# A change to a kernel

A Trainium2 kernel in raw Bass. Each change is traced through the code before it is run; then its result is given, and at the end why.

## The inputs

From the reference program:

~~~python
kernel_name = 'mk_flamingo_gated_d4_seqx_r8_ae3f27'
~~~

The reference program's inputs, by name, type and shape:

~~~text
x: float32 [32, 128, 128]
ctx_1024: float32 [32, 128, 128]
g_xattn: float32 [4]
g_ffn: float32 [4]
L0_xattn_Wq: float32 [128, 128]
L0_xattn_bq: float32 [128]
L0_xattn_Wk: float32 [128, 128]
L0_xattn_bk: float32 [128]
L0_xattn_Wv: float32 [128, 128]
L0_xattn_bv: float32 [128]
L0_xattn_Wo: float32 [128, 128]
L0_xattn_bo: float32 [128]
L0_ffn_gate_w: float32 [16, 128]
L0_ffn_w_gate: float32 [16, 128, 64]
L0_ffn_w_up: float32 [16, 128, 64]
L0_ffn_w_down: float32 [16, 64, 128]
L0_ffn_sw_gate: float32 [128, 64]
L0_ffn_sw_up: float32 [128, 64]
L0_ffn_sw_down: float32 [64, 128]
L1_xattn_hW: float32 [128, 128]
L1_xattn_hb: float32 [128]
L1_xattn_cW: float32 [128, 128]
L1_xattn_cb: float32 [128]
L1_xattn_qW: float32 [128, 128]
L1_xattn_qb: float32 [128]
L1_xattn_kW: float32 [128, 128]
L1_xattn_kb: float32 [128]
L1_xattn_vW: float32 [128, 128]
L1_xattn_vb: float32 [128]
L1_xattn_oW: float32 [128, 128]
L1_xattn_ob: float32 [128]
L1_ffn_w1: float32 [512, 128]
L1_ffn_b1: float32 [512]
L1_ffn_w2: float32 [128, 512]
L1_ffn_b2: float32 [128]
L2_xattn_Wq: float32 [128, 128]
L2_xattn_bq: float32 [128]
L2_xattn_Wk: float32 [128, 128]
L2_xattn_bk: float32 [128]
L2_xattn_Wv: float32 [128, 128]
L2_xattn_bv: float32 [128]
L2_xattn_Wo: float32 [128, 128]
L2_xattn_bo: float32 [128]
L2_ffn_W_r: float32 [128, 128]
L2_ffn_W_k: float32 [128, 128]
L2_ffn_W_v: float32 [128, 128]
L2_ffn_mu_r: float32 [128]
L2_ffn_mu_k: float32 [128]
L3_xattn_Wq: float32 [128, 128]
L3_xattn_Wk: float32 [128, 128]
L3_xattn_Wv: float32 [128, 128]
L3_xattn_Wp: float32 [128, 128]
L3_xattn_bp: float32 [128]
L3_ffn_w_freq_real: float32 [128, 128]
L3_ffn_w_freq_imag: float32 [128, 128]
L3_ffn_bias: float32 [128]
~~~

## The kernel

This version passes the check below. Parts that the changes do not touch are left out, as marked.

~~~python
from contextlib import ExitStack
import concourse.bass as bass
from concourse import mybir
F32 = mybir.dt.float32
BF16 = mybir.dt.bfloat16
ALU = mybir.AluOpType
ACT = mybir.ActivationFunctionType
AX = mybir.AxisListType
MAX_OVER_PARTITIONS = bass.bass_isa.ReduceOp.max
B = 32
T = 128
D = 128
LN_EPS = 1e-5
ATT_BUFS = 4
GB = 4
GROUPS = B // GB
GT = GB * T
class Slot:
    def __init__(self, loop, fixed, total=B, bufs=ATT_BUFS):
        self.loop, self.fixed, self.total, self.bufs = loop, fixed, total, bufs
# ... lines 21 to 32 left out
def run_slots(eng, step, lags, peel, total=B, bufs=ATT_BUFS):
    for it in range(peel):
        step(Slot(None, it, total, bufs))
    with eng.Fori(0, (total - peel) // bufs) as i:
# ... lines 37 to 40 left out
def reach(eng, sem, value):
    if not isinstance(value, int) or value > 0:
        eng.wait_ge(sem, value)
def reach_carried(eng, sem, value, scratch):
    reach(eng, sem, value)
# ... lines 46 to 61 stand in the diff
            self.inv_ready = ctx.enter_context(nc.semaphore(f"{tag}_inv_ready"))
    def mean(self, b):
        return self.mv[:, b, 0:1]
    def scale(self, b):
        return self.rstd[:, b:b + 1]
    def row_stats(self, dve, n):
        for j in range(GB):
# ... lines 69 to 113 stand in the diff
    SCALE = 8.0 ** -0.5
    BUFS = 4
    Q_PARTS = (0, 0, 1, 0, 2, 1)
    K_PARTS = (0, 1, 0, 2, 0, 1)
    READS = 16 * 2 * len(Q_PARTS)
    S_LAG, NEG_LAG, E_LAG, PV_LAG, T_LAG, OUT_LAG = 6, 7, 8, 9, 10, 11
    V_LAG, Y_LAG = 4, 12
    STEPS = B + OUT_LAG
    def __init__(self, nc, ctx, tag, g, banks, x, norm, tg, ctx_t, w, biases, scratch, after=None):
        def sb(name, shape, dt=F32):
            return ctx.enter_context(nc.sbuf_tensor(f"{tag}_{name}", shape, dt))
        def sem(name):
            return ctx.enter_context(nc.semaphore(f"{tag}_{name}"))
        H, DK, PAIRS = self.H, self.DK, self.PAIRS
        self.g, self.x, self.norm, self.tg, self.ctx_t, self.w = g, x, norm, tg, ctx_t, w
        self.biases, self.scratch, self.after = biases, scratch, after
        self.parts_t = [sb(f"parts_t{i}", [128, 2, PAIRS, GT], BF16) for i in range(3)]
# ... lines 131 to 137 left out
        self.rowmax = [sb(f"rowmax{i}", [T, 2, PAIRS]) for i in range(self.BUFS)]
        self.maxrest = [sb(f"maxrest{i}", [T, 2, PAIRS]) for i in range(self.BUFS)]
# ... lines 140 to 146 left out
        self.zeros = sb("zeros", [128, 2, PAIRS])
        self.ctx_in = [sem(f"ctx_in{i}") for i in range(3)]
        self.part_in = [sem(f"part_in{i}") for i in range(3)]
        self.xn_ready, self.xt_made, self.xn_taken = sem("xn_ready"), sem("xt_made"), sem("xn_taken")
        self.q_made, self.q_high, self.q_rest, self.q_step, self.q_cut, self.q_written = (
            sem(f"q_{k}") for k in ("made", "high", "rest", "step", "cut", "written"))
# ... lines 153 to 159 stand in the diff
        self.e_ready, self.probs_ready, self.pv_done = sem("e_ready"), sem("probs_ready"), sem("pv_done")
        self.out_h_ready, self.o2_ready, self.rden_ready, self.out_n_ready = (
            sem(k) for k in ("out_h_ready", "o2_ready", "rden_ready", "out_n_ready"))
        self.out_turned, self.out_t_ready, self.y_made, self.x_ready = (
            sem(k) for k in ("out_turned", "out_t_ready", "y_made", "x_ready"))
        self.ps_s = banks["s"].rearrange("p (a j t) -> p a j t", a=2, j=4)
        self.ps_e = banks["e"].rearrange("p (a j t) -> p a j t", a=2, j=4)
        self.ps_o, self.ps_n, self.ps_a, self.ps_y = (banks[k].rearrange("p (b t) -> p b t", b=GB) for k in "onay")
        self.flat_a = banks["a"]
        self.o2 = self.ps_n[:, 0:2].rearrange("t c (x r) -> t (c x) r", r=16)
        self.ps_neg = self.ps_n[:, 2].rearrange("p (u c) -> p u c", u=2)[:, 0].bitcast(BF16)
    def group(self, s, u, lag=0):
        n = (s - u - lag) // GB
# ... lines 173 to 189 stand in the diff
            eng.memset(self.v_aug[i][:], 0.0).then_inc(self.v_clear, 1)
            eng.wait_ge(self.v_clear, 3 * i + 1)
            eng.memset(pairs[:, :, 8:16], 1.0).then_inc(self.v_clear, 1)
            eng.memset(pairs[:, :, 56:64], 1.0).then_inc(self.v_clear, 1)
    def clear_maxima(self, eng):
        for i in range(self.BUFS):
            eng.memset(self.negmax[i][:], 0.0).then_inc(self.neg_clear, 1)
        eng.memset(self.zeros[:], 0.0).then_inc(self.neg_clear, 1)
    def context(self, sp, n):
        reach(sp, self.v_made, n - 2)
        sp.dma_start(self.ctx_b[n % 3][:], self.ctx_t[GB * n:GB * n + GB].rearrange("b d t -> d b t"))\
          .then_inc(self.ctx_in[n % 3], 16)
    def spread(self, sp, n, side, order):
# ... lines 203 to 216 stand in the diff
            self.spread(sp, n, 0, self.Q_PARTS)
            if n + 2 < GROUPS:
# ... lines 219 to 225 left out
    def cut_q(self, pool, n):
        parts = self.q_parts[n % 2]
        pool.wait_ge(self.q_rest, n + 1)
# ... lines 229 to 231 left out
    def gpsimd(self, pool, s):
        n = self.batch(s, self.NEG_LAG)
        if n is not None:
            neg, m, r = self.negmax[n % self.BUFS], self.rowmax[n % self.BUFS], self.maxrest[n % self.BUFS]
            if n == 0:
                pool.wait_ge(self.neg_clear, self.BUFS + 1)
# ... lines 238 to 248 left out
        n = self.group(s, 1)
        if n is not None:
            self.cut_k(pool, n)
        n = self.group(s, 2)
        if n is not None:
# ... lines 254 to 265 stand in the diff
            if half == 0:
                reach(dve, self.negmax_ready, n - self.BUFS + 1)
            dve.tensor_reduce(self.rowmax[n % self.BUFS][:, :, 4 * half:4 * half + 4], self.ps_s, AX.X,
# ... lines 269 to 273 left out
        if n is not None:
# ... lines 275 to 278 left out
            dve.tensor_tensor(self.out_n[n % 2][:], self.o2[:, :, 0:self.DK],
                              self.rden[:].unsqueeze(2).to_broadcast([T, self.H, self.DK]),
# ... lines 281 to 291 left out
        if n is not None:
            dve.wait_ge(self.q_high, n + 1)
            reach(dve, self.q_cut, n)
            dve.scalar_tensor_tensor(self.q_left[:], self.flat_a, self.w["bq"], self.q_parts[n % 2][:, 0],
                                     ALU.add, ALU.subtract).then_inc(self.q_rest, 1)
        n = self.group(s, 2, self.Y_LAG)
        if n is not None:
            rows = self.x[:, GB * n:GB * n + GB, :]
            dve.wait_ge(self.y_made, n + 1)
            dve.scalar_tensor_tensor(rows, self.ps_y, self.tg, rows, ALU.mult, ALU.add).then_inc(self.x_ready, 1)
# ... lines 302 to 307 left out
    def scalar(self, act, s):
        def exponentials(n, half):
            act.wait_ge(self.e_ready, 2 * n + half + 1)
            reach(act, self.pv_done, 2 * n + half - 1)
            act.activation(self.probs[half][:], self.ps_e, ACT.Exp, scale=self.SCALE).then_inc(self.probs_ready, 1)
        n = self.batch(s, self.T_LAG)
        if n is not None:
            act.wait_ge(self.pv_done, 2 * n + 2)
            reach(act, self.o2_ready, n - 1)
            act.activation(self.out_h[n % 2][:], self.ps_o[:, 0:2], ACT.Copy).then_inc(self.out_h_ready, 1)
        n = self.batch(s, self.E_LAG)
        if n is not None:
            act.wait_ge(self.neg_turned, n + 1)
            reach(act, self.e_ready, 2 * n - 2)
            act.activation(self.negmax_t[n % 2][:], self.ps_neg, ACT.Copy).then_inc(self.neg_taken, 1)
# ... lines 323 to 326 left out
        if n is not None:
            act.wait_ge(self.xt_made, n + 1)
            reach(act, self.q_made, n)
            act.activation(self.xn_t[:], self.flat_a, ACT.Copy).then_inc(self.xn_taken, 1)
# ... lines 331 to 357 left out
    def tensor(self, pe, s):
# ... lines 359 to 371 left out
        def shifted(n, half):
            j4 = n % GB
            pt, neg, pick = self.parts_t[n // GB % 3], self.negmax_t[n % 2], g["pick"]
# ... lines 375 to 471 left out
class Front:
    def __init__(self, nc, ctx, tag, g, x, mean, rstd):
        self.x, self.mean, self.rstd, self.ident = x, mean, rstd, g["ident"]
        self.rows = [ctx.enter_context(nc.sbuf_tensor(f"{tag}_rows{i}", [T, GB, D], F32)) for i in range(2)]
        self.ps = ctx.enter_context(nc.psum_tensor(f"{tag}_ps_rows", [D, GB, T], F32))
        self.rows_ready = ctx.enter_context(nc.semaphore(f"{tag}_rows_ready"))
        self.turned = ctx.enter_context(nc.semaphore(f"{tag}_rows_turned"))
        self.taken = ctx.enter_context(nc.semaphore(f"{tag}_rows_taken"))
    def normalise(self, dve, it):
        if it.live(0):
            n, b = it.batch(0), it.buf(0)
            reach(dve, self.turned, n - 1)
            for j in range(GB):
                last = dve.tensor_scalar(self.rows[b][:, j], self.x[:, n * GB + j, :],
                                         self.mean[:, bass.ds(n * GB + j, 1)], self.rstd[:, bass.ds(n * GB + j, 1)],
                                         ALU.subtract, ALU.mult)
            last.then_inc(self.rows_ready, 1)
# ... lines 489 to 496 left out
class Experts:
    E, HID, TILES = 16, 64, 9
    K = GROUPS * TILES
    DOWN_LAG = 2
    ROUTE = 6
    def __init__(self, nc, ctx, tag, g, banks, x, norm, tg, w, gate_t, sd, scratch, before, after=None):
        def sb(name, shape, dt=F32):
            return ctx.enter_context(nc.sbuf_tensor(f"{tag}_{name}", shape, dt, side="right"))
        def sem(name):
            return ctx.enter_context(nc.semaphore(f"{tag}_{name}"))
        R, E = range(2), self.E
        self.g, self.x, self.norm, self.tg, self.w, self.gate_t, self.sd = g, x, norm, tg, w, gate_t, sd
        self.scratch, self.before, self.after = scratch, before, after
        self.rows = [sb(f"rows{i}", [T, GB, D]) for i in R]
# ... lines 511 to 546 left out
    def front_vector(self, dve, n, e):
        s, E = self.ROUTE * n, self.E
# ... lines 549 to 606 left out
    def update(self, dve, n):
        rows = self.x[:, GB * n:GB * n + GB, :]
# ... lines 609 to 702 left out
def single_head_attention(nc, tag, g, x, stats, mean, rstd, tg, ctx_t, w, bo, scale, swapped):
    mapped_keys = w["wk"] is not None
    with ExitStack() as ctx:
        def sb(name, shape, dt=F32):
            return ctx.enter_context(nc.sbuf_tensor(f"{tag}_{name}", shape, dt))
        def ps(name, shape):
            return ctx.enter_context(nc.psum_tensor(f"{tag}_{name}", shape, F32))
        def sem(name):
            return ctx.enter_context(nc.semaphore(f"{tag}_{name}"))
        R = range(2)
# ... lines 713 to 730 left out
        q_ready, k_ready, v_ready = sem("q_ready"), sem("k_ready"), sem("v_ready")
# ... lines 732 to 738 left out
        with nc.Block() as block:
            @block.sync
            def _(sp):
                def step(it):
                    if it.live(0):
                        n, b = it.batch(0), it.buf(0)
                        reach(sp, v_made if mapped_keys else s_ready, n - 1)
                        sp.dma_start(cs[b][:], ctx_t[bass.ds(n * GB, GB)].rearrange("j d t -> d j t")).then_inc(ctx_in[b], 16)
                run_slots(sp, step, LAGS, PEEL, GROUPS, 2)
# ... lines 748 to 791 left out
            def _(act):
                def step(it):
# ... lines 794 to 803 left out
                    if it.live(2):
# ... lines 805 to 807 left out
                        for j in range(GB):
                            last = act.activation(probs[b][:, j], ps_s[:, j], ACT.Exp, bias=top[b][:, j:j + 1],
                                                  scale=scale, accum_out=total[b][:, j:j + 1])
# ... lines 811 to 881 left out
        for i, (second, first) in enumerate(names):
# ... lines 883 to 887 left out
        for i, (second, _) in enumerate(names):
# ... lines 889 to 891 left out
def channel_mix(nc, tag, g, x, stats, mean, rstd, tg, w):
    with ExitStack() as ctx:
        def sb(name, shape, dt=F32):
            return ctx.enter_context(nc.sbuf_tensor(f"{tag}_{name}", shape, dt))
        def ps(name, shape):
            return ctx.enter_context(nc.psum_tensor(f"{tag}_{name}", shape, F32))
        def sem(name):
            return ctx.enter_context(nc.semaphore(f"{tag}_{name}"))
        R = range(2)
# ... lines 901 to 965 left out
            def _(pool):
                def step(it):
                    if it.live(2):
                        n, b = it.batch(2), it.buf(2)
                        reach(pool, v_made, n - 1)
                        reach(pool, relu_ready, n + 1)
                        pool.tensor_tensor(squared[b][:], relu[b][:], relu[b][:], ALU.mult).then_inc(squared_ready, 1)
                run_slots(pool, step, LAGS, PEEL, GROUPS, 2)
# ... lines 974 to 994 left out
def spectral_map(nc, tag, g, x, stats, mean, rstd, tg, w, bo, out_rows):
    with ExitStack() as ctx:
        def sb(name, shape, dt=F32):
            return ctx.enter_context(nc.sbuf_tensor(f"{tag}_{name}", shape, dt))
        def ps(name, shape):
            return ctx.enter_context(nc.psum_tensor(f"{tag}_{name}", shape, F32))
        def sem(name):
            return ctx.enter_context(nc.semaphore(f"{tag}_{name}"))
        R = range(2)
# ... lines 1004 to 1039 left out
            def _(act):
                def step(it):
                    if it.live(1):
                        n, b = it.batch(1), it.buf(1)
                        reach(act, front.turned, n + 1)
                        reach(act, y_ready, n - 1)
                        act.activation(xs[b][:], front.ps[:], ACT.Copy).then_inc(front.taken, 1)
                run_slots(act, step, LAGS, PEEL, GROUPS, 2)
# ... lines 1048 to 1070 left out
def quantised_mlp(nc, tag, g, x, stats, mean, rstd, tg, w):
    F, FT = 512, 4
    MAGIC = 12582912.0
    with ExitStack() as ctx:
        def sb(name, shape, dt=F32):
            return ctx.enter_context(nc.sbuf_tensor(f"{tag}_{name}", shape, dt))
        def sem(name):
            return ctx.enter_context(nc.semaphore(f"{tag}_{name}"))
        R = range(2)
# ... lines 1080 to 1094 left out
        rows = sb("rows", [128, 2, D])
# ... lines 1096 to 1104 left out
                    dve.tensor_reduce(row_max[:, FT:5], w["w2"], AX.X, ALU.max)
                    dve.tensor_reduce(row_min[:, 0:FT], w1, AX.X, ALU.min)
                    dve.tensor_reduce(row_min[:, FT:5], w["w2"], AX.X, ALU.min).then_inc(maxed, 1)
# ... lines 1108 to 1116 left out
                    dve.tensor_scalar(w2q[:], w["w2"], s_w_inv[:, FT:5], MAGIC, ALU.mult, ALU.add).then_inc(wq_step, 1)
# ... lines 1118 to 1127 left out
                def _(pe):
                    pe.wait_ge(wq_step, 3)
                    for f in range(FT):
                        pe.transpose(ps_w[0][:, f], w1q[:, f], g["ident"])
                        last = pe.transpose(ps_w[1][:, f], w2q[:, 128 * f:128 * f + 128], g["ident"])
                    last.then_inc(w_turned, 1)
# ... lines 1134 to 1149 left out
                def _(act):
                    def step(it):
                        if it.live(1):
                            n = it.batch(1)
                            reach(act, front.turned, n + 1)
                            act.activation(x_t[:, bass.ds(n * GT, GT)], front.ps[:].rearrange("d j t -> d (j t)"),
                                           ACT.Copy).then_inc(turned_ready, 1)
                    run_slots(act, step, LAGS, PEEL, GROUPS, 2)
                @block.tensor
                def _(pe):
                    def step(it):
                        front.turn(pe, it, turned_ready)
                    run_slots(pe, step, LAGS, PEEL, GROUPS, 2)
# ... lines 1163 to 1188 left out
                    def _(pool):
                        pool.wait_ge(local_max, 1)
                        pool.partition_all_reduce(peak[:, col:col + 1], local[:], 128, MAX_OVER_PARTITIONS).then_inc(whole_max, 1)
        scales("in", 0, w["b1"], b1q[:], 0, FT)
        with ExitStack() as inner:
# ... lines 1194 to 1197 left out
            with nc.Block() as block:
# ... lines 1199 to 1226 left out
                def _(act):
                    def step(it):
                        if it.live(0):
                            n, b = it.batch(0), it.buf(0)
                            reach(act, clipped, n - 1)
                            act.activation(xi[b][:], x_t[:, bass.ds(n * GT, GT)], ACT.Identity, bias=magic[:],
                                           scale=s_x_inv[:, 0:1]).then_inc(rounded, 1)
                        if it.live(1):
                            n, b = it.batch(1), it.buf(1)
                            reach(act, h_made, n + 1)
                            for f in range(FT):
                                last = act.activation(hid[:, n, f], ps_h[b][f][:], ACT.Relu, bias=b1q[:, f:f + 1],
                                                      scale=steps[:, f:f + 1])
# ... lines 1240 to 1247 left out
                def _(pe):
                    pe.matmul(ps_r[:, 0], steps[:, FT:5].to_broadcast([128, 128]), g["ident"], start=True, stop=True)
                    pe.matmul(ps_r[:, 1], b2q[:].to_broadcast([128, 128]), g["ident"], start=True, stop=True)\
                      .then_inc(rows_made, 1)
                @block.vector
                def _(dve):
                    dve.wait_ge(rows_made, 1)
                    dve.tensor_scalar(rows[:], ps_r[:], tg, None, ALU.mult)
# ... lines 1256 to 1285 left out
                def _(act):
                    def step(it):
                        if it.live(0):
                            n, b = it.batch(0), it.buf(0)
                            reach(act, hq_ready, n - 1)
                            act.activation(hi[b][:], hid[:, n], ACT.Identity, bias=magic[:], scale=s_x_inv[:, 1:2])\
                               .then_inc(rounded_h, 1)
                    run_slots(act, step, LAGS, PEEL, GROUPS, 2)
# ... lines 1294 to 1320 left out
def layernorm_statistics(nc, tag, g, stats, mean, rstd, row_inv=None, beside=None):
    beside = beside or {}
    with ExitStack() as ctx:
        def sb(name):
            return ctx.enter_context(nc.sbuf_tensor(f"{tag}_{name}", [128, B], F32))
        half, gap2, var, eps_var, root, inv = (sb(k) for k in ("half", "gap2", "var", "eps_var", "root", "inv"))
        step = ctx.enter_context(nc.semaphore(f"{tag}_step"))
        to_root = ctx.enter_context(nc.semaphore(f"{tag}_to_root"))
        rooted = ctx.enter_context(nc.semaphore(f"{tag}_rooted"))
        with nc.Block() as block:
            @block.vector
            def _(dve):
# ... lines 1333 to 1338 left out
                dve.tensor_scalar(mean[:], mean[:], 0.5, None, ALU.mult).then_inc(step, 1)
# ... lines 1340 to 1355 left out
                dve.reciprocal(rstd[:], inv[:]).then_inc(to_root, 1)
                if row_inv is not None:
                    dve.wait_ge(to_root, 3)
                    dve.tensor_tensor(var[:], var[:], rstd[:], ALU.mult).then_inc(to_root, 1)
                    dve.wait_ge(to_root, 4)
                    dve.scalar_tensor_tensor(var[:], var[:], float(D), rstd[:], ALU.mult, ALU.mult).then_inc(to_root, 1)
# ... lines 1362 to 1372 left out
                    dve.reciprocal(row_inv[:], inv[:]).then_inc(step, 1)
            @block.scalar
            def _(act):
                act.wait_ge(to_root, 1)
                act.activation(root[:], eps_var[:], ACT.Sqrt).then_inc(rooted, 1)
                if row_inv is not None:
                    act.wait_ge(to_root, 5)
                    act.activation(root[:], var[:], ACT.Sqrt).then_inc(rooted, 1)
                if "scalar" in beside:
                    beside["scalar"](act)
            if "tensor" in beside:
                @block.tensor
                def _(pe):
                    beside["tensor"](pe)
            if "gpsimd" in beside:
                @block.gpsimd
                def _(pool):
                    beside["gpsimd"](pool)
            if "sync" in beside:
                @block.sync
                def _(sp):
                    beside["sync"](sp)
PACK = [
    ("ident", 128), ("gates", 8), ("wq0", 128), ("wkv0", 256), ("bq0", 1), ("bk0", 1),
    ("wo0", 128), ("wo2", 128), ("bv0", 1), ("bo0", 1), ("bq2", 1), ("bk2", 1), ("bv2", 1), ("bo2", 1),
    ("ob", 1), ("bp", 1), ("fb", 1), ("pick", 8),
# ... lines 1399 to 1401 left out
    ("w1", 512), ("b1", 4), ("w2", 512), ("b2", 1),
    ("wq2", 128), ("wkv2", 256),
    ("wr_t", 128), ("wk_t", 128), ("wv_t", 128), ("mu_r", 1), ("mu_k", 1),
    ("q3_t", 128), ("k3_t", 128), ("v3", 128), ("p3", 128), ("dft_cos", 128), ("dft_sin", 128), ("dft_nsin", 128),
    ("fr", 128), ("fi", 128),
# ... lines 1407 to 1420 stand in the diff
    return banks
def opening(nc, g, x, x_rows, pack, wp, w, tg, biases, gate_in, down_in, ctx_t, scratch, combine, pick):
    E, HID = gate_in.shape[0], down_in.shape[0]
    with ExitStack() as ctx:
        def sb(name, shape, dt=F32):
            return ctx.enter_context(nc.sbuf_tensor(name, shape, dt))
# ... lines 1427 to 1433 stand in the diff
        rest, cut = sb("rest", [128, 5]), sb("cut", [128, 5, 3], BF16)
# ... lines 1435 to 1464 stand in the diff
                load(act, 0)
# ... lines 1466 to 1475 stand in the diff
                        m0.front_scalar(act, n, e)
                for k in range(2, m0.K):
# ... lines 1478 to 1481 left out
            def _(pool):
                def gate_norms():
                    s, y, f, r = (gn[:, i:i + 1] for i in range(4))
                    half = halves[0:E, 0:1]
                    pool.wait_ge(gate_step, 2)
                    pool.tensor_scalar(s, s, 1e-24, None, ALU.max).then_inc(gate_step, 1)
                    pool.wait_ge(gate_step, 3)
                    pool.tensor_tensor(y, s, half, ALU.pow).then_inc(gate_step, 1)
                    pool.wait_ge(gate_step, 4)
                    pool.tensor_tensor(f, s, y, ALU.mult).then_inc(gate_step, 1)
                    pool.wait_ge(gate_step, 5)
                    pool.tensor_tensor(f, f, y, ALU.mult).then_inc(gate_step, 1)
                    pool.wait_ge(gate_step, 6)
                    pool.tensor_scalar(f, f, -0.5, 1.5, ALU.mult, ALU.add).then_inc(gate_step, 1)
# ... lines 1496 to 1522 stand in the diff
                    dve.wait_ge(w_loaded[1], 16)
                    dve.tensor_copy(rest[:, 2:5], wp[:, CUTS[2] - 11:CUTS[2] - 8]).then_inc(bias_step, 1)
                    dve.wait_ge(bias_mapped, 1)
                    dve.tensor_tensor(rest[:, 0:1], ps_c[:, 0:1], w["bo0"], ALU.add).then_inc(bias_step, 1)
                    dve.tensor_tensor(rest[:, 1:2], ps_c[:, 1:2], w["bo2"], ALU.add).then_inc(bias_step, 1)
                    for part in range(3):
                        dve.wait_ge(bias_step, 3 + 2 * part)
                        dve.tensor_copy(cut[:, :, part], rest[:]).then_inc(bias_step, 1)
# ... lines 1531 to 1559 stand in the diff
                        m0.expert_vector(dve, EXPERT_AT[s])
                    for n, e in FRONT_AT.get(s, ()):
# ... lines 1562 to 1567 left out
            def _(pe):
                pe.wait_ge(w_loaded[0], 16)
                a0.tensor(pe, 0)
# ... lines 1571 to 1594 stand in the diff
                            for i in range(2, 5):
                                pe.wait_ge(w_loaded[i], 16)
                        m0.expert_tensor(pe, EXPERT_AT[s])
                    for n, e in FRONT_AT.get(s, ()):
                        m0.front_tensor(pe, n, e)
                for k in range(2, m0.K + m0.DOWN_LAG):
# ... lines 1601 to 1614 stand in the diff
                a.context(sp, 0)
                a.context(sp, 1)
# ... lines 1617 to 1640 stand in the diff
                for s in range(a.STEPS):
                    a.tensor(pe, s)
def build(nc, x_in, ctx_t, pack, gate_in, down_in, out):
    x_rows = x_in.rearrange("b t d -> t b d")
    out_rows = out.rearrange("b t d -> t b d")
    with ExitStack() as ctx:
        def sb(name, shape, dt=F32):
            return ctx.enter_context(nc.sbuf_tensor(name, shape, dt))
# ... lines 1649 to 1653 left out
        x = sb("x", [T, B, D])
        stats, mean, rstd = sb("stats", [T, B, 6]), sb("mean", [T, B]), sb("rstd", [T, B])
        tg = sb("tg", [128, 8])
        ident_bf, ones_bf = sb("ident_bf", [128, 128], BF16), sb("ones_bf", [128, 128], BF16)
        pick = sb("pick", [128, 8, 128], BF16)
# ... lines 1659 to 1665 stand in the diff
                 "bk": made[:, 385:386], "bv": made[:, 386:387], "wo": w["ow_t"]}
        with ExitStack() as inner:
            layernorm_statistics(nc, "n1a", g, stats, mean, rstd, beside=fused_projections(nc, inner, "f1", w, fused))
        single_head_attention(nc, "a1", g, x, stats, mean, rstd, tg[:, 1:2], ctx_t, fused, biases[:, 2],
                              float(D) ** -0.5, False)
        layernorm_statistics(nc, "n1b", g, stats, mean, rstd)
        quantised_mlp(nc, "m1", g, x, stats, mean, rstd, tg[:, 5:6], w)
        used = sorted(nc.released_uncleared_semaphores)
        with nc.Block() as block:
            @block.gpsimd
            def _(pool):
                for number in used:
                    if number - 1 not in used:
                        end = number
                        while end in used:
# ... lines 1681 to 1687 stand in the diff
        with ExitStack() as inner:
            ps_a = inner.enter_context(nc.psum_tensor("f3_ps", [D, D], F32))
# ... lines 1690 to 1692 left out
            def copy(act):
                act.wait_ge(multiplied, 1)
                act.activation(made[:, 0:D], ps_a[:], ACT.Copy)
            layernorm_statistics(nc, "n3a", g, stats, mean, rstd, beside={
                "gpsimd": lambda pool: pool.memset(none, 0.0), "tensor": product, "scalar": copy})
        plain = {"wq": made[:, 0:D], "wk": None, "wv": w["v3"], "wo": w["p3"], "bq": none, "bk": none}
        single_head_attention(nc, "a3", g, x, stats, mean, rstd, tg[:, 3:4], ctx_t, plain, biases[:, 3], 0.25, True)
        spectral_map(nc, "m3", g, x, stats, mean, rstd, tg[:, 7:8], w, biases[:, 4], out_rows)
def kernel(**inputs):
# ... lines 1702 to 1707 left out
    pick = np.zeros((128, 8))
# ... lines 1709 to 1761 left out
~~~

## The check

Each version is built for the chip and then run in the instruction-level simulator with its race detector on. The run must end, and the outputs must be finite and agree with the reference within bounds. A version can fail by a data race, a semaphore race, a deadlock, NaN or inf, wrong values, a read of memory that it has not written, or a refusal by the build. The simulator fills memory that was never written with NaN and refuses most reads of bytes that still belong to an earlier tile.

## Change 1, to the kernel above

~~~diff
--- before.py
+++ after.py
@@ -46,16 +46,18 @@
     if not isinstance(value, int):
         eng.tensor_tensor(scratch, scratch, scratch, ALU.mult)
 class RowNorm:
-    def __init__(self, nc, ctx, tag, x, halves, with_inverse=False):
+    def __init__(self, nc, ctx, tag, x, halves, with_inverse=False, stats=None):
         def sb(name, shape):
             return ctx.enter_context(nc.sbuf_tensor(f"{tag}_{name}", shape, F32))
         self.x, self.halves, self.with_inverse = x, halves, with_inverse
-        self.stats, self.mv = sb("stats", [T, B, 6]), sb("mv", [T, B, 2])
+        self.stats = sb("stats", [T, B, 6]) if stats is None else stats
+        self.mv = sb("mv", [T, B, 2])
         self.rstd, self.eps_var, self.fix = sb("rstd", [T, B]), sb("eps_var", [T, B]), sb("fix", [T, B])
         self.rough = sb("rough", [T, B])
         self.stats_made, self.mv_ready = (ctx.enter_context(nc.semaphore(f"{tag}_{k}")) for k in ("stats_made", "mv_ready"))
         self.step = ctx.enter_context(nc.semaphore(f"{tag}_step"))
         self.ready = ctx.enter_context(nc.semaphore(f"{tag}_ready"))
+        self.inverts, self.row_inverts = 0, 0
         if with_inverse:
             self.square, self.row_inv = sb("square", [T, B]), sb("row_inv", [T, B])
             self.inv_step = ctx.enter_context(nc.semaphore(f"{tag}_inv_step"))
@@ -69,45 +71,47 @@
             last = dve.bn_stats(self.stats[:, GB * n + j, :], self.x[:, GB * n + j, :])
         last.then_inc(self.stats_made, 1)
         dve.wait_ge(self.stats_made, n + 1)
+        self.aggregate(dve, n)
+    def aggregate(self, dve, n):
         for j in range(GB):
             last = dve.bn_aggr(self.mv[:, GB * n + j, :], self.stats[:, GB * n + j, :])
         last.then_inc(self.mv_ready, 1)
-    def invert(self, pool, n):
-        rows = slice(GB * n, GB * n + GB)
+    def invert(self, pool, first, end):
+        rows, s = slice(GB * first, GB * end), 5 * self.inverts
         var, ev, r, f, y = self.mv[:, rows, 1], self.eps_var[:, rows], self.rstd[:, rows], self.fix[:, rows], self.rough[:, rows]
-        half = self.halves[:, 0:GB]
-        pool.wait_ge(self.mv_ready, n + 1)
+        self.inverts += 1
+        pool.wait_ge(self.mv_ready, end)
         pool.tensor_scalar(ev, var, LN_EPS, None, ALU.add).then_inc(self.step, 1)
-        pool.wait_ge(self.step, 5 * n + 1)
-        pool.tensor_tensor(y, ev, half, ALU.pow).then_inc(self.step, 1)
-        pool.wait_ge(self.step, 5 * n + 2)
+        pool.wait_ge(self.step, s + 1)
+        pool.tensor_tensor(y, ev, self.halves[:, rows], ALU.pow).then_inc(self.step, 1)
+        pool.wait_ge(self.step, s + 2)
         pool.tensor_tensor(f, ev, y, ALU.mult).then_inc(self.step, 1)
-        pool.wait_ge(self.step, 5 * n + 3)
+        pool.wait_ge(self.step, s + 3)
         pool.tensor_tensor(f, f, y, ALU.mult).then_inc(self.step, 1)
-        pool.wait_ge(self.step, 5 * n + 4)
+        pool.wait_ge(self.step, s + 4)
         pool.tensor_scalar(f, f, -0.5, 1.5, ALU.mult, ALU.add).then_inc(self.step, 1)
-        pool.wait_ge(self.step, 5 * n + 5)
-        pool.tensor_tensor(r, y, f, ALU.mult).then_inc(self.ready, 1)
-    def invert_rows(self, pool, n):
-        rows = slice(GB * n, GB * n + GB)
+        pool.wait_ge(self.step, s + 5)
+        pool.tensor_tensor(r, y, f, ALU.mult).then_inc(self.ready, end - first)
+    def invert_rows(self, pool, first, end):
+        rows, k = slice(GB * first, GB * end), 7 * self.row_inverts
         var, s, r, f, y = self.mv[:, rows, 1], self.square[:, rows], self.rstd[:, rows], self.fix[:, rows], self.rough[:, rows]
-        half = self.halves[:, 0:GB]
-        pool.wait_ge(self.ready, n + 1)
+        self.row_inverts += 1
+        pool.wait_ge(self.ready, end)
         pool.tensor_tensor(s, var, r, ALU.mult).then_inc(self.inv_step, 1)
-        pool.wait_ge(self.inv_step, 7 * n + 1)
+        pool.wait_ge(self.inv_step, k + 1)
         pool.tensor_tensor(s, s, r, ALU.mult).then_inc(self.inv_step, 1)
-        pool.wait_ge(self.inv_step, 7 * n + 2)
+        pool.wait_ge(self.inv_step, k + 2)
         pool.tensor_scalar(s, s, float(D), 1e-24, ALU.mult, ALU.max).then_inc(self.inv_step, 1)
-        pool.wait_ge(self.inv_step, 7 * n + 3)
-        pool.tensor_tensor(y, s, half, ALU.pow).then_inc(self.inv_step, 1)
-        pool.wait_ge(self.inv_step, 7 * n + 4)
+        pool.wait_ge(self.inv_step, k + 3)
+        pool.tensor_tensor(y, s, self.halves[:, rows], ALU.pow).then_inc(self.inv_step, 1)
+        pool.wait_ge(self.inv_step, k + 4)
         pool.tensor_tensor(f, s, y, ALU.mult).then_inc(self.inv_step, 1)
-        pool.wait_ge(self.inv_step, 7 * n + 5)
+        pool.wait_ge(self.inv_step, k + 5)
         pool.tensor_tensor(f, f, y, ALU.mult).then_inc(self.inv_step, 1)
-        pool.wait_ge(self.inv_step, 7 * n + 6)
+        pool.wait_ge(self.inv_step, k + 6)
         pool.tensor_scalar(f, f, -0.5, 1.5, ALU.mult, ALU.add).then_inc(self.inv_step, 1)
-        pool.wait_ge(self.inv_step, 7 * n + 7)
-        pool.tensor_tensor(self.row_inv[:, rows], y, f, ALU.mult).then_inc(self.inv_ready, 1)
+        pool.wait_ge(self.inv_step, k + 7)
+        pool.tensor_tensor(self.row_inv[:, rows], y, f, ALU.mult).then_inc(self.inv_ready, end - first)
 class ManyHeads:
     H, DK = 16, 8
     PAIRS = 8
@@ -153,7 +157,8 @@
         self.k_made, self.k_high, self.k_rest, self.k_step, self.k_cut, self.k_written = (
             sem(f"k_{k}") for k in ("made", "high", "rest", "step", "cut", "written"))
         self.v_made, self.v_ready = sem("v_made"), sem("v_ready")
-        self.parts_clear, self.v_clear, self.neg_clear = sem("parts_clear"), sem("v_clear"), sem("neg_clear")
+        self.parts_clear = [sem(f"parts_clear{i}") for i in range(3)]
+        self.v_clear, self.neg_clear = sem("v_clear"), sem("neg_clear")
         self.s_ready, self.max_ready = sem("s_ready"), sem("max_ready")
         self.neg_step, self.negmax_ready = sem("neg_step"), sem("negmax_ready")
         self.neg_turned, self.neg_taken = sem("neg_turned"), sem("neg_taken")
@@ -173,17 +178,21 @@
         return n if (s - u - lag) % GB == 0 and 0 <= n < GROUPS else None
     def batch(self, s, lag):
         return s - lag if 0 <= s - lag < B else None
-    def normalise(self, eng, n):
+    def normalise(self, eng, n, part=slice(0, GB)):
         reach(eng, self.xt_made, n - 1)
-        if self.norm.ready is not None:
-            eng.wait_ge(self.norm.ready, n + 1)
-        for j in range(GB):
+        eng.wait_ge(self.norm.ready, n + 1)
+        for j in range(GB)[part]:
             b = GB * n + j
             last = eng.tensor_scalar(self.xn[n % 2][:, j], self.x[:, b, :], self.norm.mean(b), self.norm.scale(b),
                                      ALU.subtract, ALU.mult)
-        last.then_inc(self.xn_ready, 1)
-    def clear_parts(self, eng, i):
-        eng.memset(self.parts_t[i][:].bitcast(F32), 0.0).then_inc(self.parts_clear, 1)
+        if part.stop == GB:
+            last.then_inc(self.xn_ready, 1)
+    def clear_parts(self, pool, i):
+        pool.memset(self.parts_t[i][:].bitcast(F32), 0.0).then_inc(self.parts_clear[i], 1)
+    def clear_parts_scalar(self, act, i):
+        flat = self.parts_t[i][:].rearrange("p s r t -> p (s r t)").bitcast(F32)
+        act.activation(flat, self.g["ident"][:, 0:1].to_broadcast([128, 2 * self.PAIRS * GT // 2]), ACT.Copy,
+                       scale=0.0).then_inc(self.parts_clear[i], 1)
     def clear_values(self, eng):
         for i in range(2):
             pairs = self.v_aug[i][:].rearrange("t b (p a) e -> t (b p) (a e)", a=2)
@@ -203,14 +212,17 @@
         rows = self.scratch[n, side].rearrange("(p i) c t -> i p c t", i=16)
         for slot, part in enumerate(order):
             sp.dma_start(self.parts_t[n % 3][slot:128:8, side], rows[:, :, part]).then_inc(self.part_in[n % 3], 16)
-    def sync(self, sp):
+    def sync(self, sp, between=None):
         for n in range(GROUPS):
             sp.wait_ge(self.k_cut, n + 1)
             sp.dma_start(self.scratch[n, 1], self.k_parts[n % 2][:]).then_inc(self.k_written, 16)
-            sp.wait_ge(self.parts_clear, min(n + 1, 3))
+            if n < 3:
+                sp.wait_ge(self.parts_clear[n], 1)
             reach(sp, self.e_ready, 8 * (n - 2))
             sp.wait_ge(self.k_written, 16 * (n + 1))
             self.spread(sp, n, 1, self.K_PARTS)
+            if between is not None:
+                between(n)
             sp.wait_ge(self.q_cut, n + 1)
             sp.dma_start(self.scratch[n, 0], self.q_parts[n % 2][:]).then_inc(self.q_written, 16)
             sp.wait_ge(self.q_written, 16 * (n + 1))
@@ -254,12 +266,10 @@
             self.cut_q(pool, n)
         n = self.group(s, 3)
         if n is not None and 2 <= n + 1 < GROUPS:
-            self.normalise(pool, n + 1)
-        n = self.group(s, 2, self.Y_LAG)
-        if n is not None and self.after is not None:
-            self.after.invert(pool, n)
-            if self.after.with_inverse:
-                self.after.invert_rows(pool, n)
+            self.normalise(pool, n + 1, slice(0, 2))
+        n = self.group(s, 0)
+        if n is not None and n >= 2:
+            self.normalise(pool, n, slice(2, GB))
     def vector(self, dve, s):
         def row_maxima(n, half):
             dve.wait_ge(self.s_ready, 2 * n + half + 1)
@@ -1407,14 +1417,6 @@
 ]
 PACKED = sum(n for _, n in PACK)
 CUTS = [sum(n for _, n in PACK[:k]) for k in (0, 6, 18, 20, 22, len(PACK))]
-class PlainNorm:
-    ready = None
-    def __init__(self, mean, rstd):
-        self.means, self.rstd = mean, rstd
-    def mean(self, b):
-        return self.means[:, b:b + 1]
-    def scale(self, b):
-        return self.rstd[:, b:b + 1]
 def psum_banks(nc, ctx, tag):
     banks = {k: ctx.enter_context(nc.psum_tensor(f"{tag}_{k}", [128, 2 * GT], F32))[:] for k in "se"}
     banks.update({k: ctx.enter_context(nc.psum_tensor(f"{tag}_{k}", [128, GT], F32))[:] for k in "onay"})
@@ -1427,7 +1429,7 @@
         def sem(name):
             return ctx.enter_context(nc.semaphore(name))
         banks = psum_banks(nc, ctx, "ps")
-        halves = sb("halves", [128, GB])
+        halves = g["halves"]
         norm_a, norm_m = RowNorm(nc, ctx, "na", x, halves), RowNorm(nc, ctx, "nm", x, halves, True)
         gate_t, sd = sb("gate_t", [D, E]), sb("sd", [2 * HID, D])
         gr, gsq, gn = sb("gr", [E, D]), sb("gsq", [E, D]), sb("gn", [E, 8])
@@ -1435,30 +1437,31 @@
         w0 = {"wq_t": w["wq0"], "wkv_t": w["wkv0"], "wo_t": w["wo0"], "bq": w["bq0"], "bk": w["bk0"]}
         a0 = ManyHeads(nc, ctx, "a0", g, banks, x, norm_a, tg[:, 0:1], ctx_t, w0, biases[:, 0], scratch, norm_m)
         m0 = Experts(nc, ctx, "m0", g, banks, x, norm_m, tg[:, 4:5], w, gate_t, sd, combine, a0)
-        x_loaded = [sem(f"x_loaded{i}") for i in range(4)]
+        x_loaded = [sem(f"x_loaded{i}") for i in range(GROUPS)]
         w_loaded = [sem(f"w_loaded{i}") for i in range(5)]
         gate_loaded, ones_made, ident_made, pick_made, tg_made = (sem(k) for k in ("gate_loaded", "ones_made", "ident_made", "pick_made", "tg_made"))
         halves_made, bias_mapped, bias_step, bias_rows, biases_made = (
             sem(k) for k in ("halves_made", "bias_mapped", "bias_step", "bias_rows", "biases_made"))
         gate_step, gate_turned, gate_made = sem("gate_step"), sem("gate_turned"), sem("gate_made")
-        ps_c, ps_gate = banks["y"], banks["o"]
+        ps_c, ps_gate = banks["y"], banks["a"]
         ps_r = banks["e"][0:3, 0:5 * D].rearrange("p (n d) -> p n d", n=5)
         def load(eng, i):
             eng.dma_start(wp[:, CUTS[i]:CUTS[i + 1]], pack[:, CUTS[i]:CUTS[i + 1]]).then_inc(w_loaded[i], 16)
         with nc.Block() as block:
             @block.sync
             def _(sp):
-                def rows(i):
-                    sp.dma_start(x[:, 8 * i:8 * i + 8], x_rows[:, 8 * i:8 * i + 8]).then_inc(x_loaded[i], 16)
+                def rows(n):
+                    sp.dma_start(x[:, GB * n:GB * n + GB], x_rows[:, GB * n:GB * n + GB]).then_inc(x_loaded[n], 16)
+                def more_rows(n):
+                    for i in ((2, 3), (4, 5, 6, 7))[n] if n < 2 else ():
+                        rows(i)
                 a0.context(sp, 0)
                 rows(0)
+                rows(1)
                 a0.context(sp, 1)
-                rows(1)
                 sp.dma_start(gr[:], gate_in).then_inc(gate_loaded, 16)
                 sp.dma_start(sd[HID:2 * HID], down_in).then_inc(gate_loaded, 16)
-                rows(2)
-                rows(3)
-                a0.sync(sp)
+                a0.sync(sp, more_rows)
                 m0.sync(sp)
             @block.scalar
             def _(act):
@@ -1466,10 +1469,14 @@
                 load(act, 1)
                 act.wait_ge(w_loaded[0], 16)
                 act.activation(tg[:], w["gates"], ACT.Tanh).then_inc(tg_made, 1)
-                for s in range(a0.STEPS):
+                a0.scalar(act, 0)
+                a0.clear_parts_scalar(act, 1)
+                a0.scalar(act, 1)
+                a0.clear_parts_scalar(act, 2)
+                for s in range(2, a0.STEPS):
                     a0.scalar(act, s)
-                    if s in (6, 10, 14):
-                        load(act, 2 + (s - 6) // 4)
+                    if s in (7, 11, 15):
+                        load(act, 2 + (s - 7) // 4)
                     if s in EXPERT_AT:
                         m0.expert_scalar(act, EXPERT_AT[s])
                     for n, e in FRONT_AT.get(s, ()):
@@ -1496,27 +1503,34 @@
                     pool.wait_ge(gate_step, 7)
                     pool.tensor_tensor(r, y, f, ALU.mult).then_inc(gate_step, 1)
                 pool.memset(halves[:], -0.5).then_inc(halves_made, 1)
+                a0.clear_parts(pool, 0)
                 pool.memset(g["ones_bf"][:], 1.0).then_inc(ones_made, 1)
                 a0.clear_maxima(pool)
                 pool.wait_ge(w_loaded[0], 16)
                 pool.tensor_copy(g["ident_bf"][:], w["ident"]).then_inc(ident_made, 1)
-                a0.clear_parts(pool, 0)
                 pool.wait_ge(halves_made, 1)
                 a0.gpsimd(pool, 1)
-                norm_a.invert(pool, 0)
+                norm_a.invert(pool, 0, 2)
                 a0.gpsimd(pool, 2)
-                norm_a.invert(pool, 1)
-                a0.clear_parts(pool, 1)
+                a0.gpsimd(pool, 5)
+                a0.gpsimd(pool, 6)
                 pool.wait_ge(w_loaded[1], 16)
                 pool.tensor_copy(pick[:], w["pick"].unsqueeze(2).to_broadcast([128, 8, 128])).then_inc(pick_made, 1)
+                norm_a.invert(pool, 2, 4)
+                a0.clear_values(pool)
+                a0.gpsimd(pool, 7)
                 gate_norms()
-                a0.clear_values(pool)
-                for s in range(3, a0.STEPS):
+                for s in range(8, a0.STEPS):
                     a0.gpsimd(pool, s)
-                    if s == 3:
-                        a0.clear_parts(pool, 2)
-                    if 3 <= s < 3 + GROUPS - 2:
-                        norm_a.invert(pool, s - 1)
+                    if s == 11:
+                        norm_a.invert(pool, 4, 8)
+                    if s in NORM_AT:
+                        if NORM_AT[s][0] == "rows":
+                            norm_m.invert_rows(pool, *NORM_AT[s][1:])
+                        else:
+                            norm_m.invert(pool, *NORM_AT[s][1:])
+                norm_m.invert(pool, 7, 8)
+                norm_m.invert_rows(pool, 5, 8)
             @block.vector
             def _(dve):
                 def bias_cuts():
@@ -1531,29 +1545,34 @@
                         if part < 2:
                             dve.wait_ge(bias_step, 4 + 2 * part)
                             dve.tensor_tensor(rest[:], rest[:], cut[:, :, part], ALU.subtract).then_inc(bias_step, 1)
+                def loaded_stats(n):
+                    dve.wait_ge(x_loaded[n], 16)
+                    norm_a.row_stats(dve, n)
                 a0.vector(dve, 0)
-                dve.wait_ge(x_loaded[0], 16)
-                norm_a.row_stats(dve, 0)
+                loaded_stats(0)
+                loaded_stats(1)
                 bias_cuts()
                 a0.normalise(dve, 0)
-                norm_a.row_stats(dve, 1)
                 a0.vector(dve, 1)
                 a0.normalise(dve, 1)
+                a0.vector(dve, 4)
+                loaded_stats(2)
+                a0.vector(dve, 5)
+                loaded_stats(3)
                 dve.wait_ge(bias_rows, 1)
                 dve.tensor_copy(biases[:], ps_r).then_inc(biases_made, 1)
                 dve.wait_ge(gate_loaded, 32)
                 dve.tensor_tensor(gsq[:], gr[:], gr[:], ALU.mult).then_inc(gate_step, 1)
                 dve.wait_ge(gate_step, 1)
                 dve.tensor_reduce(gn[:, 0:1], gsq[:], AX.X, ALU.add).then_inc(gate_step, 1)
-                for s in range(2, a0.STEPS):
+                for s in range(6, a0.STEPS):
                     a0.vector(dve, s)
-                    if 2 <= s < GROUPS:
-                        dve.wait_ge(x_loaded[s // 2], 16)
-                        norm_a.row_stats(dve, s)
-                    if s == 5:
+                    if 4 <= s - 3 < GROUPS:
+                        loaded_stats(s - 3)
+                    if s == 8:
                         dve.wait_ge(gate_step, 8)
                         dve.tensor_scalar(gr[:], gr[:], gn[:, 3:4], None, ALU.mult).then_inc(gate_step, 1)
-                    if s == 7:
+                    if s == 18:
                         dve.wait_ge(gate_turned, 1)
                         dve.tensor_copy(gate_t[:], ps_gate[:, 0:E]).then_inc(gate_made, 1)
                     if s in EXPERT_AT:
@@ -1571,24 +1590,25 @@
                 pe.wait_ge(w_loaded[1], 16)
                 pe.matmul(ps_c[:, 0:1], w["wo0"], w["bv0"], start=True, stop=True)
                 pe.matmul(ps_c[:, 1:2], w["wo2"], w["bv2"], start=True, stop=True).then_inc(bias_mapped, 1)
-                a0.tensor(pe, 1)
+                for s in (1, 4, 5):
+                    a0.tensor(pe, s)
                 pe.wait_ge(ident_made, 1)
                 pe.wait_ge(bias_step, 8)
                 for i in range(5):
                     last = pe.matmul(ps_r[:, i], cut[:, i], g["ident_bf"][:], start=True, stop=True)
                 last.then_inc(bias_rows, 1)
-                for s in range(2, a0.STEPS):
-                    if s == 7:
-                        pe.wait_ge(gate_step, 9)
-                        pe.transpose(ps_gate[:, 0:E], gr[:], w["ident"][0:E, 0:E]).then_inc(gate_turned, 1)
+                for s in range(6, a0.STEPS):
                     if s == 8:
                         pe.wait_ge(biases_made, 1)
                         pe.wait_ge(pick_made, 1)
-                    if s == 9:
-                        pe.wait_ge(gate_made, 1)
                     if s == 14:
                         pe.wait_ge(ones_made, 1)
                         pe.wait_ge(tg_made, 1)
+                    if s == 18:
+                        pe.wait_ge(gate_step, 9)
+                        pe.wait_ge(a0.v_ready, 3)
+                        pe.transpose(ps_gate[:, 0:E], gr[:], w["ident"][0:E, 0:E]).then_inc(gate_turned, 1)
+                        pe.wait_ge(gate_made, 1)
                     a0.tensor(pe, s)
                     if s in EXPERT_AT:
                         if EXPERT_AT[s] == 0:
@@ -1601,14 +1621,13 @@
                     m0.expert_tensor(pe, k)
                     for n, e in front_slots(k):
                         m0.front_tensor(pe, n, e)
-def many_heads_alone(nc, tag, g, x, stats, mean, rstd, tg, ctx_t, w, biases, scratch):
+NORM_AT = {31: ("rstd", 0, 2), 32: ("rows", 0, 2), 33: ("rstd", 2, 4), 34: ("rows", 2, 4), 37: ("rstd", 4, 5), 38: ("rows", 4, 5),
+           40: ("rstd", 5, 7)}
+def many_heads_alone(nc, tag, g, x, stats, tg, ctx_t, w, biases, scratch):
     with ExitStack() as ctx:
         banks = psum_banks(nc, ctx, f"{tag}_ps")
-        a = ManyHeads(nc, ctx, tag, g, banks, x, PlainNorm(mean, rstd), tg, ctx_t, w, biases, scratch)
-        def pads(pool):
-            a.clear_maxima(pool)
-            a.clear_parts(pool, 0)
-        layernorm_statistics(nc, f"{tag}_norm", g, stats, mean, rstd, beside={"gpsimd": pads})
+        norm = RowNorm(nc, ctx, f"{tag}_n", x, g["halves"], stats=stats)
+        a = ManyHeads(nc, ctx, tag, g, banks, x, norm, tg, ctx_t, w, biases, scratch)
         with nc.Block() as block:
             @block.sync
             def _(sp):
@@ -1617,24 +1636,41 @@
                 a.sync(sp)
             @block.gpsimd
             def _(pool):
+                norm.invert(pool, 0, 2)
+                a.clear_maxima(pool)
                 a.gpsimd(pool, 1)
                 a.gpsimd(pool, 2)
-                a.clear_parts(pool, 1)
-                a.clear_parts(pool, 2)
+                a.gpsimd(pool, 5)
+                a.gpsimd(pool, 6)
+                norm.invert(pool, 2, 4)
                 a.clear_values(pool)
-                for s in range(3, a.STEPS):
+                a.gpsimd(pool, 7)
+                norm.invert(pool, 4, 8)
+                for s in range(8, a.STEPS):
                     a.gpsimd(pool, s)
             @block.vector
             def _(dve):
+                norm.aggregate(dve, 0)
+                norm.aggregate(dve, 1)
+                a.vector(dve, 0)
                 a.normalise(dve, 0)
-                a.vector(dve, 0)
+                a.normalise(dve, 1)
                 a.vector(dve, 1)
-                a.normalise(dve, 1)
-                for s in range(2, a.STEPS):
+                a.vector(dve, 4)
+                for n in range(2, GROUPS):
+                    norm.aggregate(dve, n)
+                for s in range(5, a.STEPS):
                     a.vector(dve, s)
             @block.scalar
             def _(act):
-                for s in range(a.STEPS):
+                a.clear_parts_scalar(act, 0)
+                a.scalar(act, 0)
+                a.scalar(act, 1)
+                a.clear_parts_scalar(act, 1)
+                a.scalar(act, 4)
+                a.scalar(act, 5)
+                a.clear_parts_scalar(act, 2)
+                for s in range(6, a.STEPS):
                     a.scalar(act, s)
             @block.tensor
             def _(pe):
@@ -1659,7 +1695,7 @@
         biases = sb("biases", [3, 5, D], BF16)
         scratch = [nc.dram_tensor(f"scratch{i}", (GROUPS, 2, D, 3, GT), BF16, kind="Internal").ap() for i in range(2)]
         combine = nc.dram_tensor("combine", (GROUPS, 16, GB, T), F32, kind="Internal").ap()
-        g = {"ident": w["ident"], "ident_bf": ident_bf, "ones_bf": ones_bf, "pick": pick, "stats": stats}
+        g = {"ident": w["ident"], "ident_bf": ident_bf, "ones_bf": ones_bf, "pick": pick, "stats": stats, "halves": sb("halves", [128, B])}
         opening(nc, g, x, x_rows, pack, wp, w, tg, biases, gate_in, down_in, ctx_t, scratch[0], combine, pick)
         made = ctx.enter_context(nc.sbuf_tensor("made", [D, 3 * D + 3], F32))
         fused = {"wq": made[:, 0:D], "wk": made[:, D:2 * D], "wv": made[:, 2 * D:3 * D], "bq": made[:, 384:385],
@@ -1681,7 +1717,7 @@
                             end += 1
                         pool.sem_clear(range(number, end))
         w2 = {"wq_t": w["wq2"], "wkv_t": w["wkv2"], "wo_t": w["wo2"], "bq": w["bq2"], "bk": w["bk2"]}
-        many_heads_alone(nc, "a2", g, x, stats, mean, rstd, tg[:, 2:3], ctx_t, w2, biases[:, 1], scratch[1])
+        many_heads_alone(nc, "a2", g, x, stats, tg[:, 2:3], ctx_t, w2, biases[:, 1], scratch[1])
         layernorm_statistics(nc, "n2b", g, stats, mean, rstd)
         channel_mix(nc, "m2", g, x, stats, mean, rstd, tg[:, 6:7], w)
         none = made[:, 386:387]
~~~

### Trace

1. Hunks in order.
- RowNorm: optional shared `stats`; `aggregate` split out; `invert(first, end)` and `invert_rows(first, end)` count steps by `5 * self.inverts` and `7 * self.row_inverts`, and bump `ready`/`inv_ready` by `end - first`.
- ManyHeads: `parts_clear` becomes three semaphores; `normalise` takes a part; `clear_parts_scalar` zeroes on ScalarE; `sync` gets `between`; Pool `normalise` splits into halves at u=3 and u=0; `after.invert` leaves `gpsimd`.
- PlainNorm is removed.
- opening: `halves` becomes `g["halves"]` [128, 32]; `x_loaded` has 8 semaphores; `ps_gate` moves from bank "o" to "a"; the engine streams are reordered, some steps are skipped, and the gate transpose moves from step 7 to step 18.
- many_heads_alone: uses RowNorm over the existing stats, with its own clears and skipped steps.

2. RowNorm counts. `norm_a.invert(0, 2)` has s=0, waits `mv_ready` 2, runs steps 1 to 5, then adds 2 to `ready`. `invert(2, 4)` has s=5, waits 6 to 10, and `ready` becomes 4. `invert(4, 8)` has s=10, and `ready` becomes 8. A consumer waits `ready >= n + 1`, so n=1 needs 2 and n=2 needs 3: covered. `norm_m` ends with (7, 8), for a total of 2+2+1+2+1 = 8. Row inverses total 2+2+1+3 = 8. Each Pool write and the next Pool read has a wait between them.

3. Are the new operands legal? `self.halves[:, rows]` is 128 by 8 or 16, inside [128, 32], and is written by `pool.memset(halves[:], -0.5)` with `halves_made` waited before the first invert. `gate_norms` uses `halves[0:E, 0:1]`, still inside. The tensor is made in `build`, so it outlives `opening` for a2. Growth is tens of bytes.

4. `clear_parts_scalar`: `parts_t` is 2*8*512 = 8192 bf16, or 4096 fp32; the broadcast asks for 2*8*512/2 = 4096. The identity is finite and its load was waited (`act.wait_ge(w_loaded[0], 16)`), so times 0.0 gives zero. It is an SBUF write. SP waits `parts_clear[n]` for n<3 before spreading, so spreads into buffers 0, 1 and 2 are each ordered.

5. Which Pool steps are skipped? `gpsimd` acts at s=1, 5 (`cut_k`), 2, 6 (`cut_q`), s=7 for the first half of group 2, s=8 for the second half, and batches from s=7. Steps 0, 3 and 4 are empty. The order 1, 2, 5, 6, 7, 8 loses nothing. `normalise(2, slice(0, 2))` at s=7 needs `ready` 3, which `invert(2, 4)` gave before it in both programs.

6. Row loads: `more_rows(0)` sends groups 2 and 3 after the first k spread, `more_rows(1)` sends 4 to 7. DVE waits `x_loaded[2]` after `vector(4)`. SP gets there with `k_cut` 1, from Pool step 1, and `parts_clear[0]`: no cycle. For n=4, DVE waits at s=7; SP needs `k_cut` 2 from Pool step 5. Closed. The last, n=7, is at s=10; Pool's `invert(4, 8)` at s=11 needs `mv_ready` 8, reached.

7. Opening start. DVE does stats 0 and 1, `bias_cuts`, then `normalise(0)`, which waits for `ready` 1. Pool needs `mv_ready` 2, already issued ahead of that wait. PE runs 0, the bias matmuls, then 1, 4, 5, then `ps_r`; DVE waits `bias_rows` after `vector(5)`. DVE steps 2 and 3 and PE steps 2 and 3 are dropped, so any q projection of group 0 sits in step 0 or 1. The bodies of `tensor` are left out.

8. Gate chain. Pool raises `gate_step` to 8 after step 7. DVE at s==8 scales `gr` and makes it 9. PE at s==18 executes `pe.wait_ge(gate_step, 9)`, `pe.wait_ge(a0.v_ready, 3)`, the transpose, then `pe.wait_ge(gate_made, 1)`, all before `a0.tensor(pe, 18)`. DVE at s==18 runs `a0.vector(dve, s)` first and only then `dve.wait_ge(gate_turned, 1)` and the copy that raises `gate_made`.

9. Does `vector(18)` need anything from `tensor(18)`? In `vector`, `n = self.group(s, 2, self.Y_LAG)` at s=18 gives (18-2-12)/4 = 1, so DVE runs `dve.wait_ge(self.y_made, 2)`. y of group 1 needs batches 4 to 7. Batch 7 has PV at 7+9 = 16, the T stage at 17 and the OUT stage at 7+11 = 18. The last `STEPS` index is 42 = 31+11, equal to DVE's y of group 7, 4*7+14 = 42, so the OUT stage and the y product sit in that same step. Hence PE's turn of batch 7 and y of group 1 belong to `tensor(18)`, as far as the lags show; the PE lines are left out.

10. A second dependence: `row_maxima` starts with `dve.wait_ge(self.s_ready, 2 * n + half + 1)`. S_LAG is 6 and Pool reads the maxima at NEG_LAG 7, so DVE's maxima of batch 12 fall in step 18 along with PE's scores of batch 12 by the same lag. That too would have `vector(18)` waiting on `tensor(18)`.

11. Was the previous order subject to this? There PE put the transpose before step 7 but waited `gate_made` only at s==9, while DVE copied after `vector(7)`. PE could run steps 7 and 8 meanwhile. The new code waits at once, so that slack is gone: PE holds `tensor(18)` for `gate_made`, DVE holds the copy behind `vector(18)`. VectorE is a strict FIFO by the Trainium skill, so the copy cannot pass.

12. Bank "a" itself. Is its last reader done before the transpose? q of group 4 is at step 16 or 17 (step 7), and `scalar_tensor_tensor(self.q_left[:], self.flat_a, ...)` reads the bank, finishing with `q_rest` 5. PE's printed waits are `gate_step` 9 and `v_ready` 3; `v_ready` 3 covers values of groups 0 to 2. No printed line gives `q_rest` 5 before the transpose, though hidden waits inside `tensor(17)` might. The Trainium skill's PSUM page makes a PE write beside a DVE read of one bank and quadrant a collision, so this is a possible race.

13. Alone block: DVE aggregates 0 and 1, Pool inverts, `normalise(0)` follows. `vector(4)` precedes aggregates 2 to 7, and Pool's `invert(2, 4)` waits for 4 of them. No cycle is visible. Stats come from the earlier layer as before.

14. Weighing: the counts, clears and loads close. The wait for `gate_made` ahead of `tensor(18)`, against a copy placed behind `vector(18)`, forms a cycle through `y_made` (and likely `s_ready`) on every schedule, if the hidden PE lags match. The bank "a" overlap is second. The forecast is a hang.

Verdict before the run: it deadlocks (chance of passing: 21 in 100).

### Result

The version failed with a data race.

~~~text
PsumBankConflict: PSUM bank conflict (core 0): Activation READ(ps_a) and the earlier PE WRITE(ps_a) both use PSUM bank 6, partitions 0-31, and nothing orders them: the earlier instruction is PE instruction #728 and engine Activation is only synchronized with PE instructions through #719.
Prior Instruction I-3891 :  PE Matmult wait:S[a0_v_ready]>=3 out=[dt.float32@ps_a_set:[[512, 128], [1, 16]]] in=[dt.float32@wp_set:[[7719, 16], [1, 16]], dt.float32@gr_set:[[128, 16], [1, 128]]] start_tensor_calc=True stop_tensor_calc=True is_transpose=True tile_size=(32, 128) tile_position=(0, 0)  update:S[gate_turned]++1
Current Instruction I-456 : ACT Activation wait:S[a0_q_written]>=48 out=[dt.bfloat16@a0_q_parts0_set:[[1536, 128], [1, 512]]] in=[dt.float32@ps_a_set:[[512, 128], [1, 512]], dt.float32@wp_set+520:[[7719, 128], [1, 1]], 1, 0] func=ActivationFunctionType.Identity  update:S[a0_q_high]++1
~~~

## Trying a fix

Step 12 found it: PE #728 overwrites `ps_a` (bank 6) after `v_ready` 3, while ACT I-456 (`a0_q_written` >= 48, group 4) still reads q. PE needs `q_rest` 5, which follows `q_high` 5. Steps 9 and 10's likely cycle needs the gate copy before `vector(18)`.

~~~diff
--- before.py
+++ after.py
@@ -1567,4 +1567,7 @@
                 dve.tensor_reduce(gn[:, 0:1], gsq[:], AX.X, ALU.add).then_inc(gate_step, 1)
                 for s in range(6, a0.STEPS):
+                    if s == 18:
+                        dve.wait_ge(gate_turned, 1)
+                        dve.tensor_copy(gate_t[:], ps_gate[:, 0:E]).then_inc(gate_made, 1)
                     a0.vector(dve, s)
                     if 4 <= s - 3 < GROUPS:
@@ -1573,7 +1576,4 @@
                         dve.wait_ge(gate_step, 8)
                         dve.tensor_scalar(gr[:], gr[:], gn[:, 3:4], None, ALU.mult).then_inc(gate_step, 1)
-                    if s == 18:
-                        dve.wait_ge(gate_turned, 1)
-                        dve.tensor_copy(gate_t[:], ps_gate[:, 0:E]).then_inc(gate_made, 1)
                     if s in EXPERT_AT:
                         m0.expert_vector(dve, EXPERT_AT[s])
@@ -1608,4 +1608,5 @@
                         pe.wait_ge(gate_step, 9)
                         pe.wait_ge(a0.v_ready, 3)
+                        pe.wait_ge(a0.q_rest, 5)
                         pe.transpose(ps_gate[:, 0:E], gr[:], w["ident"][0:E, 0:E]).then_inc(gate_turned, 1)
                         pe.wait_ge(gate_made, 1)
~~~

VectorE raises `q_rest` to 5 only after both readers of group 4's q, likely in step 17, because its steps 2 and 3 are skipped for group 0. PE then transposes, VectorE copies before `vector(18)`, and `gate_made` releases `tensor(18)`, so neither side waits on the other's step 18. The main risk is another hidden reader of bank "a", or a later fault in the reordered streams that this race hid. Chance of passing: 77 in 100.

The patched version stopped with an error in the simulator.

~~~text
RuntimeError: Attempt to wait on semaphore #201 m1_hq_ready but uncleared and last updated by gate_made
~~~

### A second try, on top of the first

The run got past the opening: the bank race is gone, no hang came, and a fault that the race hid now shows. The message says that semaphore #201, waited on as `m1_hq_ready`, still holds what `gate_made` left. Change 1 adds six semaphores to the opening: `x_loaded` grows from 4 to 8 and `parts_clear` from 1 to 3. The only printed clearing of released numbers stands after `quantised_mlp` m1, so opening, a1 and m1 share one supply. Likely the six extra use up the clean numbers, and m1 takes an opening number uncleared. A repair can clear the opening's numbers before later blocks reuse them. Clearing right after `opening` covers a1 and m1 alike, and keeps the per-buffer semaphores.

~~~diff
--- before.py
+++ after.py
@@ -1699,4 +1699,14 @@
         g = {"ident": w["ident"], "ident_bf": ident_bf, "ones_bf": ones_bf, "pick": pick, "stats": stats, "halves": sb("halves", [128, B])}
         opening(nc, g, x, x_rows, pack, wp, w, tg, biases, gate_in, down_in, ctx_t, scratch[0], combine, pick)
+        opened = sorted(nc.released_uncleared_semaphores)
+        with nc.Block() as block:
+            @block.gpsimd
+            def _(pool):
+                for number in opened:
+                    if number - 1 not in opened:
+                        end = number
+                        while end in opened:
+                            end += 1
+                        pool.sem_clear(range(number, end))
         made = ctx.enter_context(nc.sbuf_tensor("made", [D, 3 * D + 3], F32))
         fused = {"wq": made[:, 0:D], "wk": made[:, D:2 * D], "wv": made[:, 2 * D:3 * D], "bq": made[:, 384:385],
~~~

The new block repeats the pattern that already clears before a2, at a point where every opening semaphore has been released, so m1 should get clean numbers. The later clearing still handles a1 and m1. The risks are a build rule against clearing twice, and an unseen fault in a2, whose new start has not yet run: its clears, its `aggregate` counts and its skipped steps. The pattern itself is proven, so a pass is more likely than not. Chance of passing: 80 in 100.

The patched version passed the check.

Both faults are gone: the check passes. The `q_rest` wait and the clear after `opening` are cures, though that six semaphores used up the clean numbers is inferred from left-out allocations. Moving the gate copy ahead of `vector(18)` guards against an unproven cycle that rests on left-out PE lines. VectorE now holds step 18 for the transpose. No hunk was run alone, and the patched version was not run on a chip.

## Why change 1 failed

The deciding rule, in the message and the Trainium skill's PSUM page: two engines on one bank and quadrant must be ordered. `v_ready` counts groups of values, and `v_ready` 3 says nothing about q of group 4. A chip is harmed too: a simultaneous access collides, and an earlier write replaces q in columns 0 to 15. Before change 1 the transpose went to bank "o" before step 7, and `gate_made` was waited for at step 9, where PV begins.

The second rule: a semaphore number handed on to a later block keeps its old count until it is cleared, so a wait on it could pass on that count. Before change 1 the one clearing ahead of a2 was enough for the check.

The trace in hindsight. Step 14 went wrong. It put the hang first, "on every schedule, if the hidden PE lags match", and "The bank "a" overlap is second". By step 8's own order the transpose precedes `pe.wait_ge(gate_made, 1)`, so PE issues the unordered transpose before that wait can block, and the conflict is reported at ACT's later read.

Step 12 had nearly the whole fault, including the missing `q_rest` 5. It then softened it to "possible" on the thought that unseen waits in `tensor(17)` might help. It named only the DVE reader; `dve.wait_ge(self.q_high, n + 1)` in front of that reader pointed to an earlier stage on the same q.

Step 1 listed the larger `parts_clear` and `x_loaded`, but no step asked whether the semaphore numbers still last until the clearing ahead of a2. That was the second fault, which the first one hid.

Two slips changed nothing. In step 3 `halves` grows by 28 fp32, which is 112 bytes per partition and not tens, and the slices are also 4 and 12 wide for `norm_m`. In step 13 `mv_ready` 4 counts aggregates 0 to 3, so only two of aggregates 2 to 7 are waited for.

The runs do not settle the cycle of steps 9 to 11. The failing version stopped at the conflict, and the patched version cannot have it, because its gate copy stands ahead of `vector(18)`. It remains likely.

To carry over. When a PE write is moved into a PSUM bank that a pipeline still uses, find the last access to that bank on each other engine and check that the waits in front of the write cover it, directly or through another engine's wait, as `q_rest` covers ACT's read through `q_high`. When ranking faults, place each at its instruction: an unordered write is issued before a wait that comes after it can hang. When a change adds semaphores, count them against the supply that lasts until the next clearing.
